# Pacing the Pool engine's token scatters against the shared-expert blocks

A Trainium2 kernel in raw Bass, reviewed for correctness before it was run.

## The reference

~~~python
import numpy as np
import jax
import jax.numpy as jnp
def _softmax(x, axis=-1):
    return jax.nn.softmax(x, axis=axis)
def _gelu(x):
    return jax.nn.gelu(x, approximate=True)
def _silu(x):
    return jax.nn.silu(x)
def _sigmoid(x):
    return jax.nn.sigmoid(x)
def _layernorm(x, axis=-1, eps=1e-05):
    m = jnp.mean(x, axis=axis, keepdims=True)
    v = jnp.var(x, axis=axis, keepdims=True)
    return (x - m) / jnp.sqrt(v + eps)
def _scatter_add(tgt, idx, src, axis=0):
    return tgt.at[idx].add(src)
def _segment_sum(src, seg, n):
    return jax.ops.segment_sum(src, seg, n)
kernel_name = 'mk_seq_preln_d1_jaxref_r4_b359d8'
def setup_inputs(seed: int=0):
    np.random.seed(seed)
    _w = jnp.asarray
    def _L0_attn_setup():
        import jax, jax.numpy as jnp
        import numpy as np
        import math
        N_HEAD = 16
        ROPE_BASE = 10000.0
        def _rope_as_in_source(x):
            B, H, T, hd = x.shape
            theta = 1.0 / ROPE_BASE ** (jnp.arange(0, hd, 2, dtype=jnp.float32) / hd)
            ang = jnp.arange(H, dtype=jnp.float32)[:, None] * theta[None, :]
            cos = jnp.cos(ang)[None, :, None, :]
            sin = jnp.sin(ang)[None, :, None, :]
            xr = x.reshape(B, H, T, hd // 2, 2)
            out = jnp.stack([xr[..., 0] * cos - xr[..., 1] * sin, xr[..., 1] * cos + xr[..., 0] * sin], axis=-1)
            return out.reshape(B, H, T, hd)
        key = jax.random.key(seed)
        ks = jax.random.split(key, 5)
        B, T, C = (2, 512, 256)
        s = 0.02
        return {'x': jax.random.normal(ks[0], (B, T, C), dtype=jnp.float32), 'W_attn': jax.random.normal(ks[1], (C, 3 * C), dtype=jnp.float32) * s, 'b_attn': jnp.zeros((3 * C,), dtype=jnp.float32), 'W_proj': jax.random.normal(ks[2], (C, C), dtype=jnp.float32) * s, 'b_proj': jnp.zeros((C,), dtype=jnp.float32)}
    _L0_attn_in = _L0_attn_setup()
    def _L0_ffn_setup():
        import jax, jax.numpy as jnp
        import numpy as np
        EPS = 1e-05
        LN_EPS = 1e-05
        NUM_EXPERTS = 8
        TOP_K = 2
        HIDDEN = 256
        INTER = 512
        def _swiglu(x, wg, wu, wd):
            return jax.nn.silu(x @ wg) * (x @ wu) @ wd
        key = jax.random.key(seed)
        ks = jax.random.split(key, 10)
        B, S, H, I, E = (8, 1024, HIDDEN, INTER, NUM_EXPERTS)
        std_h = 1.0 / np.sqrt(H)
        std_i = 1.0 / np.sqrt(I)
        return {'x': jax.random.normal(ks[0], (B, S, H), dtype=jnp.float32), 'ln_scale': jnp.ones((H,), dtype=jnp.float32), 'ln_bias': jnp.zeros((H,), dtype=jnp.float32), 'gate_w': jax.random.normal(ks[1], (E, H), dtype=jnp.float32) * 0.01, 'Wg': jax.random.normal(ks[2], (E, H, I), dtype=jnp.float32) * std_h, 'Wu': jax.random.normal(ks[3], (E, H, I), dtype=jnp.float32) * std_h, 'Wd': jax.random.normal(ks[4], (E, I, H), dtype=jnp.float32) * std_i, 'sWg': jax.random.normal(ks[5], (H, I), dtype=jnp.float32) * std_h, 'sWu': jax.random.normal(ks[6], (H, I), dtype=jnp.float32) * std_h, 'sWd': jax.random.normal(ks[7], (I, H), dtype=jnp.float32) * std_i}
    _L0_ffn_in = _L0_ffn_setup()
    _d = {'L0_attn_x': _L0_attn_in['x'], 'L0_attn_W_attn': _L0_attn_in['W_attn'], 'L0_attn_b_attn': _L0_attn_in['b_attn'], 'L0_attn_W_proj': _L0_attn_in['W_proj'], 'L0_attn_b_proj': _L0_attn_in['b_proj'], 'L0_ffn_ln_scale': _L0_ffn_in['ln_scale'], 'L0_ffn_ln_bias': _L0_ffn_in['ln_bias'], 'L0_ffn_gate_w': _L0_ffn_in['gate_w'], 'L0_ffn_Wg': _L0_ffn_in['Wg'], 'L0_ffn_Wu': _L0_ffn_in['Wu'], 'L0_ffn_Wd': _L0_ffn_in['Wd'], 'L0_ffn_sWg': _L0_ffn_in['sWg'], 'L0_ffn_sWu': _L0_ffn_in['sWu'], 'L0_ffn_sWd': _L0_ffn_in['sWd']}
    _x0 = _d['L0_attn_x']
    _d['L0_attn_x'] = jax.random.normal(jax.random.fold_in(jax.random.key(seed), 1), (16, 512, 256), dtype=_x0.dtype)
    del _x0
    return _d
def reference(L0_attn_x, L0_attn_W_attn, L0_attn_b_attn, L0_attn_W_proj, L0_attn_b_proj, L0_ffn_ln_scale, L0_ffn_ln_bias, L0_ffn_gate_w, L0_ffn_Wg, L0_ffn_Wu, L0_ffn_Wd, L0_ffn_sWg, L0_ffn_sWu, L0_ffn_sWd):
    def _L0_attn_ref(x, W_attn, b_attn, W_proj, b_proj):
        import jax, jax.numpy as jnp
        import numpy as np
        import math
        N_HEAD = 16
        ROPE_BASE = 10000.0
        def _rope_as_in_source(x):
            B, H, T, hd = x.shape
            theta = 1.0 / ROPE_BASE ** (jnp.arange(0, hd, 2, dtype=jnp.float32) / hd)
            ang = jnp.arange(H, dtype=jnp.float32)[:, None] * theta[None, :]
            cos = jnp.cos(ang)[None, :, None, :]
            sin = jnp.sin(ang)[None, :, None, :]
            xr = x.reshape(B, H, T, hd // 2, 2)
            out = jnp.stack([xr[..., 0] * cos - xr[..., 1] * sin, xr[..., 1] * cos + xr[..., 0] * sin], axis=-1)
            return out.reshape(B, H, T, hd)
        B, T, C = x.shape
        H = N_HEAD
        hd = C // H
        qkv = x @ W_attn + b_attn
        q, k, v = jnp.split(qkv, 3, axis=2)
        q = q.reshape(B, T, H, hd).transpose(0, 2, 1, 3)
        k = k.reshape(B, T, H, hd).transpose(0, 2, 1, 3)
        v = v.reshape(B, T, H, hd).transpose(0, 2, 1, 3)
        q = _rope_as_in_source(q)
        k = _rope_as_in_source(k)
        att = jnp.einsum('bhqd,bhkd->bhqk', q, k) * (1.0 / math.sqrt(hd))
        causal = jnp.tril(jnp.ones((T, T), dtype=bool))
        att = jnp.where(causal[None, None, :, :], att, -jnp.inf)
        att = jax.nn.softmax(att, axis=-1)
        y = jnp.einsum('bhqk,bhkd->bhqd', att, v)
        y = y.transpose(0, 2, 1, 3).reshape(B, T, C)
        return y @ W_proj + b_proj
    def _L0_ffn_ref(x, ln_scale, ln_bias, gate_w, Wg, Wu, Wd, sWg, sWu, sWd):
        import jax, jax.numpy as jnp
        import numpy as np
        EPS = 1e-05
        LN_EPS = 1e-05
        NUM_EXPERTS = 8
        TOP_K = 2
        HIDDEN = 256
        INTER = 512
        def _swiglu(x, wg, wu, wd):
            return jax.nn.silu(x @ wg) * (x @ wu) @ wd
        B, S, H = x.shape
        xf = x.reshape(-1, H)
        mu = jnp.mean(xf, axis=-1, keepdims=True)
        var = jnp.var(xf, axis=-1, keepdims=True)
        xn = (xf - mu) * jax.lax.rsqrt(var + LN_EPS) * ln_scale + ln_bias
        logits = xn @ gate_w.T
        probs = jax.nn.softmax(logits, axis=-1)
        tk_probs, tk_idx = jax.lax.top_k(probs, TOP_K)
        tk_probs = tk_probs / (jnp.sum(tk_probs, axis=-1, keepdims=True) + EPS)
        onehot = tk_idx[..., None] == jnp.arange(NUM_EXPERTS)[None, None, :]
        w = jnp.sum(tk_probs[..., None] * onehot.astype(tk_probs.dtype), axis=1)
        out = _swiglu(xf, sWg, sWu, sWd)
        for e in range(NUM_EXPERTS):
            out = out + w[:, e:e + 1] * _swiglu(xf, Wg[e], Wu[e], Wd[e])
        return out.reshape(B, S, H)
    x = L0_attn_x
    x = x + _L0_attn_ref(_layernorm(x, axis=-1), L0_attn_W_attn, L0_attn_b_attn, L0_attn_W_proj, L0_attn_b_proj)
    x = x + _L0_ffn_ref(_layernorm(x, axis=-1), L0_ffn_ln_scale, L0_ffn_ln_bias, L0_ffn_gate_w, L0_ffn_Wg, L0_ffn_Wu, L0_ffn_Wd, L0_ffn_sWg, L0_ffn_sWu, L0_ffn_sWd)
    return x
_drawn_inputs = setup_inputs
def setup_inputs(seed=0):
    import zlib
    import numpy as np
    out = dict(_drawn_inputs(seed))
    spreads = {'L0_attn_b_attn': (0.0, 0.1),
     'L0_attn_b_proj': (0.0, 0.1),
     'L0_ffn_ln_scale': (1.0, 0.2),
     'L0_ffn_ln_bias': (0.0, 0.1)}
    factors = {}
    for name, (base, spread) in spreads.items():
        noise = np.random.default_rng([zlib.crc32(name.encode()), seed]).standard_normal(out[name].shape)
        drawn = base * np.exp(spread * noise) if base else spread * noise
        out[name] = jnp.asarray(drawn.astype(out[name].dtype))
    for name, factor in factors.items():
        out[name] = (out[name] * factor).astype(out[name].dtype)
    return out
~~~

## The kernel before

This version passed the check below.

Parts that the change does not touch are left out, as marked.

~~~python
from contextlib import ExitStack
import numpy as np
import concourse.bass as bass
from concourse import mybir
F32 = mybir.dt.float32
F32R = mybir.dt.float32r
F16 = mybir.dt.float16
BF16 = mybir.dt.bfloat16
I32 = mybir.dt.int32
ALU = mybir.AluOpType
ACT = mybir.ActivationFunctionType
AX_X = mybir.AxisListType.X
RMAX = bass.bass_isa.ReduceOp.max
P = 128
BEFORE_MAX = 47
EPS = 1e-5
X_SCALE = 2048.0
SHIFT_UNIT = 32768.0
MASKED = -1e30
ROWS_AHEAD = 4
GATHERED = 8
class Count:
# ... lines 23 to 30 left out
def build(nc, x, w_attn, b_attn, w_proj, b_proj, ln_scale, ln_bias, gate_w, Wg, Wu, Wd, sWg, sWu, sWd, rope, out):
    NTOK, C = x.shape
    T = 512
    NB = NTOK // T
    NT = T // P
    H = 16
    HD = C // H
    GH = 4
    NG = H // GH
    UN = 5
    LOADS = 12 * 16
    MROWS = 4 * 16
    KR = 48
    E = Wg.shape[0]
    HID = Wg.shape[2]
    TILES = NTOK // P
    BLOCKS = (2 * NTOK + E * (P - 1)) // P
    BLOCKS += BLOCKS % 2
    DBL = NTOK // P
    SINGLE = BLOCKS - 2 * DBL
    UNITS = DBL + SINGLE
    assert SINGLE >= E and DBL % 2 == 0
    CC, HC = C // P, HID // P
    WG, WU, WD = 0, 2 * CC * HID, 4 * CC * HID
    SLOT = 4 * CC * HID + 2 * HC * C
    def scratch(name, shape, dt):
        return nc.dram_tensor(name, shape, dt, kind="Internal").ap()
# ... lines 58 to 64 left out
    with ExitStack() as ctx:
        def sb(name, shape, dt):
            return ctx.enter_context(nc.sbuf_tensor(name, shape, dt))
        ctx_a = ctx.enter_context(ExitStack())
        def sb_a(name, shape, dt):
            return ctx_a.enter_context(nc.sbuf_tensor(name, shape, dt))
        def sem(name):
            return ctx.enter_context(nc.semaphore(name))
        pair_s = ctx.enter_context(nc.psum_tensor("pair_s", [P, 2, 512], F32))
        pair_t = ctx.enter_context(nc.psum_tensor("pair_t", [P, 2, 512], F32))
        bank = [pair_s[:, 0], pair_s[:, 1], pair_t[:, 0], pair_t[:, 1]]
        bank += [ctx.enter_context(nc.psum_tensor(f"bank{i}", [P, 512], F32)) for i in range(4, 8)]
# ... lines 77 to 136 left out
        x1 = sb_a("x1", [P, 2, 2, C], F32)
        st6b = sb_a("st6b", [P, 2, 6], F32)
        mvb = sb_a("mvb", [P, 2, 2], F32)
        rstdb = sb_a("rstdb", [P, 2], F32)
        xf = sb_a("xf", [P, 2, C], F32)
        xhl = sb_a("xhl", [P, 2, 2, 2, C], F16)
        ctx_a.close()
        wbuf = sb("wbuf", [P, (E + 1) * SLOT], F16)
        wraw = wbuf[:].bitcast(F32).rearrange("p (s n) -> p s n", s=E + 1)
        xrow = sb("xrow", [P, GATHERED, 2 * C], F16)
        xt = sb("xt", [P, 2, 2 * CC, P], F16)
        sg = sb("sg", [P, 2, HID], F32)
        hb = sb("hb", [P, HID], F32)
        hth = sb("hth", [P, HC, P], F16)
        htl = sb("htl", [P, HC, P], F16)
        xt2 = sb("xt2", [P, 2, 2 * CC, 2 * P], F16)
        hb2 = early[:, 0:2 * HID].rearrange("p (h n) -> p h n", h=2)
        hth2, htl2 = (early[:, 2 * HID * k:2 * HID * (k + 1)].bitcast(F16).rearrange(
            "p (a c n) -> p a c n", a=2, c=HC) for k in (1, 2))
        ysb = sb("ysb", [P, ROWS_AHEAD, C], F32)
        x1t = sb("x1t", [P, 2, C], F32)
        spare = wbuf[:, (E - 1) * SLOT:]
        lrow = spare[:, 0:4 * 4 * 2 * C].rearrange("p (a t n) -> p a t n", a=4, t=4)
        xtl = spare[:, 4 * 4 * 2 * C:4 * 4 * 2 * C + 2 * 2 * 2 * CC * P].rearrange(
            "p (a t c n) -> p a t c n", a=2, t=2, c=2 * CC)
        zero_h = sb("zero_h", [P, 2 * C], F16)
        ones_b = sb("ones_b", [P, P], BF16)
        before_b = sb("before_b", [P, P], BF16)
        rvar = sb("rvar", [P, 2, TILES], F32)
        rhalf = sb("rhalf", [P, TILES], F32)
        lg = sb("lg", [P, TILES, E], F32)
        lg2 = sb("lg2", [P, TILES, E], F32)
        tmp = sb("tmp", [P, TILES, E], F32)
        oh = sb("oh", [P, 2, TILES, E], F32)
        sel = sb("sel", [P, TILES, E], BF16)
        m12 = sb("m12", [P, 4, TILES], F32)
        rw = sb("rw", [P, 6, TILES], F32)
        iota_e = sb("iota_e", [P, E], F32)
        iota_j = sb("iota_j", [P, TILES], F32)
        iota_u = sb("iota_u", [1, UNITS], F32)
        iota_s = sb("iota_s", [1, SINGLE], F32)
        incl = sb("incl", [P, E, TILES], F32)
        zeros = sb("zeros", [P, TILES], F32)
        nblk = sb("nblk", [P, 10, E], F32)
        one_from = sb("one_from", [P, 1], F32)
        slot_f = sb("slot_f", [P, 2, TILES], F32)
        slot_i = sb("slot_i", [P, 2, TILES], I32)
        row_i = sb("row_i", [P, 3, 2, TILES], I32)
        dest_i = sb("dest_i", [P, TILES, 2], I32)
        tok_w = sb("tok_w", [P, TILES, 2, 2], I32)
        tok_rows = sb("tok_rows", [P, BLOCKS, 2], I32)
        no_tok = sb("no_tok", [P, BLOCKS, 2], I32)
        row_w = sb("row_w", [P, BLOCKS], F32)
        unit_cmp = sb("unit_cmp", [1, UNITS, E - 1], F32)
        unit_f = sb("unit_f", [1, UNITS], F32)
        unit_off = sb("unit_off", [1, UNITS], I32)
        one_cmp = sb("one_cmp", [1, SINGLE, E - 1], F32)
        one_f = sb("one_f", [1, 3, SINGLE], F32)
        spilt = sb("spilt", [1, 1], F32)
        dbl_new = sb("dbl_new", [1, DBL, E - 1], F32)
        dbl_first = sb("dbl_first", [1, DBL], F32)
        blk_f = sb("blk_f", [1, DBL, 2], F32)
        blk_turn = sb("blk_turn", [1, 2 * DBL], F32)
        blk_wait = sb("blk_wait", [1, 2 * DBL], I32)
        ps_g, ps_u, ps_h, ps_x, ps_z, ps_l = bank[0], bank[1], bank[2], bank[3], bank[4], bank[5]
        ps_x16 = ps_x[:].bitcast(F16)
        ps_lx = [bank[k][:].bitcast(F16) for k in (6, 7)]
        ps_r = bank[6:8]
        ps_gate, ps_up, ps_down = (bank[0], bank[2]), (bank[1], bank[5]), (bank[4], bank[6])
        names = ("k_filled const_in w_in x_in0 x_in1 res_in ops0 ops1 qks0 qks1 "
                 "pool_const attn_w qk_topped biascols scales_done "
                 "xn_done shift_done xnT_in xh_done xl_done qk_in qkh_done qkl_done v_in v_done "
                 "s_in max_done m_in m_done mrow_in t_in exp_done sel_done pv_in o_done "
                 "ot_in y_done yT_in yT_done pr_in x1_done xb_done "
                 "var_done rstd_done varb_done rstdb_done xf_done hi_done lo_done "
                 "x1_out0 x1_out1 xhl_out0 xhl_out1 dve_link pool_link "
                 "shw_in shsplit_done misc_in bconst row_in0 row_in1 rowg0 rowg1 rowg2 rowg3 rowg4 rowg5 rowg6 rowg7 x1t_in0 x1t_in1 w_exp "
                 "xT_in xt_done g_in sg_done u_in h_done hT_in hh_done hl_done yp_in y_out "
                 "y_st0 y_st1 lg_in top_in topped wmax_done whi_done wlo_done gprep gsum "
                 "stats_taken x1_taken route_var route_rstd exp_in exp_out sel_ready ranks_in slots_done "
                 "zero_st scattered0 scattered1 scattered2 rows_in blk_done added0 added1 added2 added3 spare_st "
                 "lrow_in0 lrow_in1 lrow_in2 lrow_in3 lxT_in lxt_done0 lxt_done1 row_w_done "
                 "weights_done pool_passed sp_passed dve_passed").split()
        S = {n: sem(n) for n in names}
        ops_in = [S["ops0"], S["ops1"]]
        qk_stored = [S["qks0"], S["qks1"]]
        x_loaded = [S["x_in0"], S["x_in1"]]
        x1_stored = [S["x1_out0"], S["x1_out1"]]
        xhl_stored = [S["xhl_out0"], S["xhl_out1"]]
        XN_BANK, QK_BANK, V_BANK = (ps_q, ps_y), (ps_s[0], ps_s[1], ps_o, ps_q), ps_t
        EXP_AT, RANKS_AT = 15, 16
        LAG, MAXIMA, M_ROWS, M_SP, O_OUT = 8, 0, 1, 2, 3
        MIX = (0, 2, 2, 3)
        XN_T, XN_HIGH, XN_LOW = ((0, 1), (0, 2)), ((0, 1), (0, 2)), ((0, 1), (0, 3))
        QK, QK_HIGH = ((0, 4), (1, 4), (2, 4), (3, 1)), ((1, 0), (2, 0), (3, 0), (3, 4))
        QK_LOW = ((1, 0), (2, 0), (3, 0), (0, 1))
        V_PROJ, V_PROJ_B, VALUES = ((1, 2), (2, 1)), ((1, 3), (2, 1)), ((1, 3), (2, 3))
        QK_STORE, QK_LOAD = ((2, 3), (0, 2)), ((2, 3), (0, 3))
        STATS, VARIANCE, RSTD, SHIFT = ((1, 0), (1, 2)), (1, 4), (1, 4), (2, 1)
        NORMALISE = ((2, 2), (2, 3), (2, 3), (3, 3))
        O_T = ((1, 4), (2, 2), (3, 2), (0, 1))
        DIVIDE = ((2, 1), (2, 2), (3, 2), (0, 2))
        Y_T, Y_OUT = ((2, 3), (0, 3)), ((3, 1), (0, 4))
        PROJ, PROJ_B = ((3, 3), (1, 1)), ((3, 4), (1, 1))
        X_BIAS = ((1, 4), (3, 2), (3, 2), (3, 2))
        X1, X1_STATS, X1_VARIANCE = ((3, 4), (1, 1)), ((0, 0), (1, 2)), ((0, 4), (2, 4))
        RSTD_B, ROWS = ((0, 4), (3, 0)), ((1, 3), (3, 1))
        HIGH, LOW = ((1, 4), (3, 1)), ((2, 0), (3, 3))
        XRES, ROWS_OUT = (1, 2), ((2, 1), (3, 4))
        PREP_MAX, PREP_TOP, PREP_SCALE, PREP_SUM = (0, 4), (1, 0), (1, 1), (1, 1)
        PREP_HIGH, PREP_LOW = ((1, 2), (1, 3), (1, 4)), ((1, 3), (1, 4), (2, 0))
        def head_lag(table, j):
            return 0 if table[j] >= O_T[0] else 1
        def half_lag(j, *tables):
            lag, before = head_lag(PROJ_B, j), PROJ_B[j]
            for table in tables:
                lag += table[j] < before
                before = table[j]
            assert lag < 2
            return lag
        STEPS = (X1, X1_STATS, X1_VARIANCE, RSTD_B, ROWS, HIGH, LOW, ROWS_OUT)
        def heads_here(at, table, b, prev, prev2):
            return [(j, b - 1 - head_lag(table, j)) for j in range(len(table))
                    if table[j] == at and (prev2 if head_lag(table, j) else prev)]
        def halves_here(at, table, b, prev, prev2):
            before = STEPS[:[table is t for t in STEPS].index(True) + 1]
            return [(j, b - 1 - half_lag(j, *before)) for j in range(2)
                    if table[j] == at and (prev2 if half_lag(j, *before) else prev)]
        def batches(engine, body):
            full = dict(cur=True, prev=True, prev2=True, nxt=True, nxt2=True)
            body(0, 0, **{**full, "prev": False, "prev2": False})
            body(1, 1, **{**full, "prev2": False})
            body(2, 0, **full)
            for b in range(3, NB - 3):
                body(b, b % 2, **full)
            body(NB - 3, 1, **full)
            body(NB - 2, 0, **{**full, "nxt2": False})
            body(NB - 1, 1, **{**full, "nxt2": False, "nxt": False})
            body(NB, 0, cur=False, prev=True, prev2=True, nxt=False, nxt2=False)
            body(NB + 1, 1, cur=False, prev=False, prev2=True, nxt=False, nxt2=False)
        row_loaded = [S["row_in0"], S["row_in1"]]
        row_gathered = [S[f"rowg{k}"] for k in range(GATHERED)]
        y_added = [S[f"added{k}"] for k in range(ROWS_AHEAD)]
        y_stored = [S["y_st0"], S["y_st1"]]
        x1_loaded = [S["x1t_in0"], S["x1t_in1"]]
        scattered = [S[f"scattered{k}"] for k in range(3)]
        lrow_loaded = [S[f"lrow_in{k}"] for k in range(4)]
        LQ = TILES // 4
        LOGITS_END = LQ // 2
        ROUTE_END = 22
        MAX_END = ROUTE_END + 3 * E
        SPLIT_AT = TILES - 2 * E
        LOADS_AT = ROUTE_END - 3 * (E // 2)
        N_SH = TILES
        N_ALL = TILES + BLOCKS
        def shared_blocks(engine, body, beside=None, first=None, second=None, middle=None, link=None, links=0):
            for n in range(4):
                body(n, n % 2, n // 2, n > 0, True)
            with engine.Fori(2, LOGITS_END // 2) as i:
                for k in range(2):
                    body(2 * i + k, k, i, True, True)
            for n in range(LOGITS_END, ROUTE_END):
                body(n, n % 2, n // 2, True, False)
                if beside:
                    beside(n)
            before = link.n if link else 0
            with engine.Fori(0, E // 2) as i:
                if link:
                    link.base = i * links
                for k in range(6):
                    body(6 * i + (ROUTE_END + k), k % 2, 3 * i + (ROUTE_END + k) // 2, True, False)
                    if first:
                        first(2 * i + k // 3, k % 3)
            if link:
                assert link.n - before == links, link.n - before
                link.base, link.n = 0, before + E // 2 * links
            for n in range(MAX_END, SPLIT_AT):
                body(n, n % 2, n // 2, True, False)
            if middle:
                middle()
            pieces = ((0, 1), (2,), (3, 4), (5,))
# ... lines 318 to 360 left out
        MATS = ((WG, CC * HID), (WU, CC * HID), (WD, HC * C))
        block = ctx.enter_context(nc.Block())
        @block.sync
        def _(sp):
            def load_x(b, par):
                sp.dma_start(x_in[:, par], xv[b]).then_inc(x_loaded[par], 16)
            def store_qk(n, par, j):
                sp.wait_ge(S["qkl_done"], 4 * n + 2 * j + 2)
                sp.sem_inc(S["sp_passed"], 1)
                if some(LOADS * (n - 1)):
                    sp.wait_ge(ops_in[j], LOADS * (n - 1))
                    sp.sem_inc(S["sp_passed"], 1)
                for part, rows in enumerate((qkh, qkl)):
                    sp.dma_start(qk_d[par, part, 2 * j:2 * j + 2].rearrange("i p t -> p i t"),
                                 rows[:, 2 * j:2 * j + 2, :]).then_inc(qk_stored[j], 16)
            def load_qk(n, par, j, third, a):
                if third == a == 0:
                    sp.wait_ge(qk_stored[j], 32 * n + 32)
                    sp.sem_inc(S["sp_passed"], 1)
                    if some(UN * (4 * (n - 2) + 2 * j + 2)):
                        sp.wait_ge(S["t_in"], UN * (4 * (n - 2) + 2 * j + 2))
                        sp.sem_inc(S["sp_passed"], 1)
                row = 64 * a + HD * third
                for op, i, part in ((q_op, 2 * j, third == 2), (k_op, 2 * j + 1, third == 1)):
                    heads = qk_d[par, int(part), i].rearrange("(c a d) t -> a d c t", a=2, d=HD)
                    sp.dma_start(op[row:row + HD, par, 4 * j:4 * j + 4, :], heads[a]).then_inc(ops_in[j], 16)
            def load_shift(G, par, g):
                sp.wait_ge(S["m_done"], G + 1)
                sp.sem_inc(S["sp_passed"], 1)
                for h in range(GH):
                    row = 64 * (h % 2) + KR
# ... lines 392 to 415 left out
            def store_half(b, j):
                sp.wait_ge(S["lo_done"], 2 * b + j + 1)
                sp.sem_inc(S["sp_passed"], 1)
                sp.dma_start(x1v[b, j], x1[:, j]).then_inc(x1_stored[j], 16)
                sp.dma_start(xhlv[b, j], xhl[:, j].rearrange("p t s c -> p t (s c)")
                             ).then_inc(xhl_stored[j], 16)
            def body(b, par, cur, prev, prev2, nxt, nxt2):
                if nxt2:
                    sp.wait_ge(S["xn_done"], b + 1)
                    sp.sem_inc(S["sp_passed"], 1)
                    load_x(b + 2, par)
                for g in range(NG):
                    G = 4 * b + g
                    has1 = (cur or g < 1) and (prev or g >= 1)
                    for s in range(UN):
# ... lines 431 to 441 left out
                        if prev and (g, s) == XRES:
                            if some(2 * (b - 1)):
                                sp.wait_ge(S["x1_done"], 2 * (b - 1))
                                sp.sem_inc(S["sp_passed"], 1)
                            sp.dma_start(xres[:], xv[b - 1]).then_inc(S["res_in"], 16)
                        for j, bp in halves_here((g, s), ROWS_OUT, b, prev, prev2):
# ... lines 448 to 452 left out
            def rows(n, par):
                if some(n - 1):
                    sp.wait_ge(S["xT_in"], n - 1)
                    sp.sem_inc(S["sp_passed"], 1)
                sp.dma_start(xrow[:, par], xhl_d[bass.ds(n * P, P), :]).then_inc(row_loaded[par], 16)
            def residual_rows(n, par):
                if some(n - 1):
                    sp.wait_ge(S["y_out"], n - 1)
                    sp.sem_inc(S["sp_passed"], 1)
                sp.dma_start(x1t[:, par], x1_d[bass.ds(n * P, P), :]).then_inc(x1_loaded[par], 16)
            def logit_rows(q, buf):
                if some(2 * q - 6):
                    sp.wait_ge(S["lxT_in"], 2 * q - 6)
                    sp.sem_inc(S["sp_passed"], 1)
                sp.dma_start(lrow[:, buf], xhl_d[bass.ds(q * 4 * P, 4 * P), :].rearrange("(t p) n -> p t n", p=P)
                             ).then_inc(lrow_loaded[buf], 16)
# ... lines 469 to 480 left out
            def body(n, par, half, prev, with_logits):
# ... lines 482 to 485 left out
                if prev:
                    sp.wait_ge(S["y_out"], n)
                    sp.sem_inc(S["sp_passed"], 1)
                    sp.dma_start(out[bass.ds((n - 1) * P, P), :], ysb[:, 1 - par]).then_inc(y_stored[1 - par], 16)
                if with_logits:
                    logit_rows(2 * n + 4, 2 * par)
                    logit_rows(2 * n + 5, 2 * par + 1)
            def load_matrix(e, k):
                if some(48 * e + 16 * k):
                    sp.wait_ge(S["w_exp"], 48 * e + 16 * k)
                    sp.sem_inc(S["sp_passed"], 1)
                (off, n), src = MATS[k], (Wg, Wu, Wd)[k]
                dst = wraw[:, bass.ds(e + 1, 1), off // 2:off // 2 + n]
# ... lines 499 to 528 left out
            n = TILES - 1
            sp.wait_ge(S["y_out"], n + 1)
            sp.dma_start(out[n * P:(n + 1) * P, :], ysb[:, n % 2]).then_inc(y_stored[n % 2], 16)
        @block.gpsimd
        def _(pool):
# ... lines 534 to 545 left out
            for half in range(2):
# ... lines 547 to 560 left out
                link.link(pool, nc.gpsimd.affine_select(
                    out=pick[rows, 1, 64:127], in_=pick[rows, 1, 64:127], compare_op=ALU.not_equal, fill=1.0, base=0,
                    pattern=[[-1, 63]], channel_multiplier=1))
            nc.gpsimd.sem_inc(S["pool_const"], 1)
            pool.wait_ge(S["pool_const"], 3)
            def input_rstd(n):
                pool.wait_ge(S["var_done"], n + 1)
                pool.sem_inc(S["pool_passed"], 1)
                nc.gpsimd.tensor_tensor(rstd[:], mv[:, :, 1], neghalf[:], ALU.pow).then_inc(S["rstd_done"], 1)
            input_rstd(0)
            pool.wait_ge(S["attn_w"], 1)
            nc.gpsimd.partition_all_reduce(qk_top[:], qk_max[:], P, RMAX).then_inc(S["qk_topped"], 1)
            input_rstd(1)
            def residual_rstd(bp, j):
                pool.wait_ge(S["varb_done"], 2 * bp + j + 1)
                pool.sem_inc(S["pool_passed"], 1)
                nc.gpsimd.tensor_tensor(rstdb[:], mvb[:, :, 1], neghalf[:, 0:2],
                                        ALU.pow).then_inc(S["rstdb_done"], 1)
            def select(G, u, half):
                pool.wait_ge(S["exp_done"], UN * G + u + 1)
                pool.sem_inc(S["pool_passed"], 1)
                bankv = prob[:, half, u]
                if u < 2:
                    blocks = [bankv[:, :, 0:P]]
                elif u < 4:
                    blocks = [bankv[:, :, 0:P], bankv[:, :, 384:512]]
                else:
                    blocks = [bankv.rearrange("p a (s n) -> p (a s) n", n=P)[:, 0:8:2, :]]
                for v in blocks:
                    last = nc.gpsimd.affine_select(out=v, in_=v, compare_op=ALU.is_ge, fill=0.0, base=0,
                                                   pattern=[[0, v.shape[1]], [1, P]], channel_multiplier=-1)
                last.then_inc(S["sel_done"], 1)
            def body(b, par, cur, prev, prev2, nxt, nxt2):
                for g in range(NG):
                    G = 4 * b + g
                    has1 = (cur or g < 1) and (prev or g >= 1)
                    has2 = (cur or g < 2) and (prev or g >= 2)
                    for s in range(UN):
                        if s >= LAG - UN and has1:
                            select(G - 1, s + UN - LAG, (g - 1) % 2)
                        elif s < LAG - UN and has2:
                            select(G - 2, s + 2 * UN - LAG, g % 2)
                        if prev:
                            for t in range(NT):
                                if (g, s) == X_BIAS[t]:
                                    if t == 0:
                                        pool.wait_ge(S["const_in"], 48)
                                        pool.wait_ge(S["res_in"], 16 * b)
                                        pool.sem_inc(S["pool_passed"], 1)
                                    last = nc.gpsimd.tensor_tensor(xres[:, t], xres[:, t], bpb[:], ALU.add)
                                    if t == NT - 1:
                                        last.then_inc(S["xb_done"], 1)
                        if nxt2:
                            if (g, s) == RSTD:
                                input_rstd(b + 2)
                        for j, bp in halves_here((g, s), RSTD_B, b, prev, prev2):
                            residual_rstd(bp, j)
                        if not cur and prev and (g, s) == PREP_TOP:
                            pool.wait_ge(S["gprep"], 1)
                            nc.gpsimd.partition_all_reduce(top[:, 1:3, :], top[:, 1:3, :], P, RMAX
                                                           ).then_inc(S["topped"], 1)
            batches(pool, body)
            pool.wait_ge(S["lo_done"], 2 * NB)
            for stored in (*x1_stored, *xhl_stored):
                pool.wait_ge(stored, 16 * NB)
            nc.gpsimd.memset(rhalf[:], -0.5)
            nc.gpsimd.memset(zero_h[:], 0.0)
            nc.gpsimd.memset(no_tok[:, :, 1], 0)
            nc.gpsimd.iota(no_tok[:, :, 0], [[0, BLOCKS]], base=NTOK, channel_multiplier=1).then_inc(S["bconst"], 1)
            nc.gpsimd.memset(ones_b[:], 1.0)
            nc.gpsimd.memset(zeros[:], 0.0)
            nc.gpsimd.iota(iota_e[:], [[1, E]], base=0, channel_multiplier=0, allow_small_or_imprecise_dtypes=True)
            nc.gpsimd.iota(iota_j[:], [[P, TILES]], base=0, channel_multiplier=0,
                           allow_small_or_imprecise_dtypes=True)
            for k in range(2):
                nc.gpsimd.iota(tok_w[:, :, k, 0], [[P, TILES]], base=0, channel_multiplier=1)
            link.link(pool, nc.gpsimd.memset(before_b[:], 1.0))
            link.link(pool, nc.gpsimd.affine_select(out=before_b[:], in_=before_b[:], compare_op=ALU.is_gt,
                                                    fill=0.0, base=0, pattern=[[1, P]], channel_multiplier=-1))
            nc.gpsimd.iota(blk_turn[:], [[16, 2 * DBL // ROWS_AHEAD], [0, ROWS_AHEAD]], base=0, channel_multiplier=0,
                           allow_small_or_imprecise_dtypes=True)
            nc.gpsimd.iota(iota_s[:], [[1, SINGLE]], base=0, channel_multiplier=0,
                           allow_small_or_imprecise_dtypes=True)
            nc.gpsimd.iota(iota_u[:, DBL:], [[1, SINGLE // 2], [0, 2]], base=DBL, channel_multiplier=0,
                           allow_small_or_imprecise_dtypes=True)
            nc.gpsimd.iota(iota_u[:, 0:DBL], [[1, DBL]], base=0, channel_multiplier=0,
                           allow_small_or_imprecise_dtypes=True).then_inc(S["bconst"], 1)
            pool.wait_ge(S["bconst"], 2)
            pool.wait_ge(S["route_var"], 1)
            nc.gpsimd.tensor_tensor(rvar[:, 1], rvar[:, 0], rhalf[:], ALU.pow).then_inc(S["route_rstd"], 1)
            pool.wait_ge(S["zero_st"], 16)
            pool.wait_ge(S["slots_done"], 1)
            pool.wait_ge(S["weights_done"], 1)
            def scatter(t):
                if t > 2:
                    pool.wait_ge(scattered[t % 3], 32 * (t // 3))
                    pool.sem_inc(S["pool_passed"], 1)
                for k in range(2):
                    pool.indirect_dma_start(
                        out=tok_d, out_offset=bass.IndirectOffsetOnAxis(ap=dest_i[:, t, k:k + 1], axis=0),
                        in_=tok_w[:, t, k, :], in_offset=None).then_inc(scattered[t % 3], 16)
            for t in range(BEFORE_MAX):
                scatter(t)
            pool.wait_ge(S["wmax_done"], 3 * E)
            nc.gpsimd.partition_all_reduce(top[:, 0, 0:3], run3[:], P, RMAX).then_inc(S["topped"], 1)
            for t in range(BEFORE_MAX, TILES):
                scatter(t)
            pool.wait_ge(S["rows_in"], 16)
            pool.wait_ge(S["spare_st"], 32)
            pool.wait_ge(S["blk_done"], 1)
            def gather(k):
                used = N_SH + k - GATHERED + 1
                pool.wait_ge(S["xT_in"], max(used, N_SH))
                pool.sem_inc(S["pool_passed"], 1)
                pool.indirect_dma_start(
                    out=xrow[:, k % GATHERED], out_offset=None, in_=xhl_d,
                    in_offset=bass.IndirectOffsetOnAxis(ap=tok_rows[:, k, 0:1], axis=0),
                ).then_inc(row_gathered[k % GATHERED], 16)
            def add(k):
                if k > 1:
                    pool.wait_ge(y_added[(k - 2) % ROWS_AHEAD], 16 * ((k - 2) // ROWS_AHEAD) + 16)
                    pool.sem_inc(S["pool_passed"], 1)
                if k > 0:
                    before = 16 * ((k - 1) // ROWS_AHEAD) + 16
                    if ROWS_AHEAD < k < 2 * DBL:
                        before = pool.value_load(blk_wait[0:1, k - 1:k], min_val=16, max_val=16 * BLOCKS)
                    pool.wait_ge(y_added[(k - 1) % ROWS_AHEAD], before)
                    pool.sem_inc(S["pool_passed"], 1)
                pool.wait_ge(S["y_out"], N_SH + k + 1)
                pool.sem_inc(S["pool_passed"], 1)
                pool.indirect_dma_start(
                    out=out, out_offset=bass.IndirectOffsetOnAxis(ap=tok_rows[:, k, 0:1], axis=0),
                    in_=ysb[:, k % ROWS_AHEAD], in_offset=None, compute_op=ALU.add
                ).then_inc(y_added[k % ROWS_AHEAD], 16)
            for k in range(GATHERED):
                gather(k)
            for par in range(2):
                pool.wait_ge(y_stored[par], 16 * (TILES // 2))
            for k in range(0, BLOCKS, 2):
                for t in range(k, k + 2):
                    if t + GATHERED < BLOCKS:
                        gather(t + GATHERED)
                for t in range(k, k + 2):
                    add(t)
            for k in range(ROWS_AHEAD):
                pool.wait_ge(y_added[k], 16 * (BLOCKS // ROWS_AHEAD))
        @block.scalar
        def _(act):
            def normalise(n, par, t):
                if t == 0:
                    act.wait_ge(S["shift_done"], n + 1)
                    if some(2 * n):
                        act.wait_ge(S["xnT_in"], 2 * n)
                last = nc.scalar.activation(xn[:, t], x_in[:, par, t], ACT.Identity, bias=shift[:, t:t + 1],
                                            scale=rstd[:, t:t + 1])
                if t == NT - 1:
                    last.then_inc(S["xn_done"], 1)
            def xn_high(n, c, src=ps_q):
                act.wait_ge(S["xnT_in"], 2 * n + c + 1)
                if some(4 * n):
                    act.wait_ge(S["qk_in"], 4 * n)
                nc.scalar.copy(xh[:, c, :], src[:]).then_inc(S["xh_done"], 1)
            def qk_high(n, i, src=ps_q):
                act.wait_ge(S["qk_in"], 4 * n + i + 1)
                if some(32 * n):
                    act.wait_ge(qk_stored[i // 2], 32 * n)
                nc.scalar.activation(qkh[:, i, :], src[:], ACT.Identity,
                                     bias=bcol[:, i:i + 1]).then_inc(S["qkh_done"], 1)
            def prologue():
                act.wait_ge(S["pool_const"], 3)
                for t in range(NT):
                    normalise(0, 0, t)
                for c in range(2):
                    xn_high(0, c, XN_BANK[c])
                act.wait_ge(S["scales_done"], 1)
                for i in range(4):
                    qk_high(0, i, QK_BANK[i])
                for t in range(NT):
                    normalise(1, 1, t)
            prologue()
            exp_by = act.alloc_register("exp_by")
            act.reg_load(exp_by, exp_scale[0:1, 0:1].bitcast(I32))
            def exponentials(G, u, half):
                if u == 0 and some(G - 1):
                    act.wait_ge(S["pv_in"], G - 1)
# ... lines 746 to 761 left out
            def body(b, par, cur, prev, prev2, nxt, nxt2):
                for g in range(NG):
                    G = 4 * b + g
# ... lines 765 to 839 left out
            def beside(n):
                if n == EXP_AT:
                    act.wait_ge(S["exp_in"], 1)
                    nc.scalar.activation(tmp[:], tmp[:], ACT.Exp)
# ... lines 844 to 860 left out
            def result(k, t, slot, turn):
# ... lines 862 to 865 left out
                nc.scalar.activation(ysb[:, here], ps_down[t][:, 0:C], ACT.Copy,
                                     scale=row_w[:, bass.ds(k, 1)]).then_inc(S["y_out"], 1)
            def routed(u, first, slot, turn, sizes):
                par, (before, n, _) = slot_parity(u, slot), sizes
# ... lines 870 to 878 left out
        def _(dve):
# ... lines 880 to 889 left out
            def variance(n):
                dve.wait_ge(S["stats_taken"], n + 1)
                dve.sem_inc(S["dve_passed"], 1)
                for t in range(NT):
                    last = nc.vector.bn_aggr(mv[:, t], st6[:, t])
# ... lines 895 to 1019 left out
            def residual_variance(bp, j):
                dve.wait_ge(S["x1_taken"], 2 * bp + j + 1)
                dve.sem_inc(S["dve_passed"], 1)
                for t in range(2):
                    last = nc.vector.bn_aggr(mvb[:, t], st6b[:, t])
# ... lines 1025 to 1077 left out
            def body(b, par, cur, prev, prev2, nxt, nxt2):
                for g in range(NG):
                    G = 4 * b + g
# ... lines 1081 to 1123 left out
            V = nc.vector
# ... lines 1125 to 1269 left out
            def result(n, par, half):
# ... lines 1271 to 1274 left out
                nc.vector.scalar_tensor_tensor(out=ysb[:, par], in0=ps_z[:, 0:C], scalar=y_s[:, 1:2],
                                               in1=x1t[:, par], op0=ALU.mult, op1=ALU.add
                                               ).then_inc(S["y_out"], 1)
            def shared(n, par, half, prev, with_logits):
                if with_logits:
# ... lines 1280 to 1289 left out
            def first(e, k):
# ... lines 1291 to 1295 left out
                link.link(dve, nc.vector.tensor_tensor(run3[:, k:k + 1], run3[:, k:k + 1], top[:, 0, k:k + 1],
                                                       ALU.max))
                nc.vector.sem_inc(S["wmax_done"], 1)
            def second(e, k):
                off, n = MATS[k]
# ... lines 1301 to 1310 left out
            AFTER = {8: route_logits, 9: lambda: largest(0, lg), 10: lambda: one_hot(0),
# ... lines 1312 to 1352 left out
        def _(pe):
# ... lines 1354 to 1522 left out
            def body(b, par, cur, prev, prev2, nxt, nxt2):
                for g in range(NG):
                    G = 4 * b + g
# ... lines 1526 to 1621 left out
            def down(n, w):
                pe.wait_ge(S["hl_done"], n + 1)
                if some(n):
                    pe.wait_ge(S["y_out"], n)
                products(ps_z[:, 0:C], [((hth[:, k, :], htl[:, k, :]), weights(w, WD, k, C, HC * C))
                                        for k in range(HC)]).then_inc(S["yp_in"], 1)
# ... lines 1628 to 1653 left out
            def beside(n):
                if n == RANKS_AT:
                    pe.wait_ge(S["sel_ready"], 1)
                    flat = sel[:].rearrange("p t e -> p (t e)")
# ... lines 1658 to 1699 left out
            def unit_down(u, par, n, free, begin):
                pe.wait_ge(S["hl_done"], 2 * u + (N_SH + 2))
                pe.wait_ge(S["y_out"], free + N_SH)
                for t in range(n):
                    products(ps_down[t][:, 0:C],
# ... lines 1705 to 1727 left out
INPUTS = ["L0_attn_x", "L0_attn_W_attn", "L0_attn_b_attn", "L0_attn_W_proj", "L0_attn_b_proj",
          "L0_ffn_ln_scale", "L0_ffn_ln_bias", "L0_ffn_gate_w", "L0_ffn_Wg", "L0_ffn_Wu", "L0_ffn_Wd",
          "L0_ffn_sWg", "L0_ffn_sWu", "L0_ffn_sWd"]
def kernel(**inputs):
# ... lines 1732 to 1742 left out
    args = [nc.dram_tensor(n, a.shape, mybir.dt.from_np(a.dtype), kind="ExternalInput").ap()
            for n, a in arrays.items()]
    rows = arrays["in_L0_attn_x"].shape[0]
    out = nc.dram_tensor("out_x", (rows + P, shape[-1]), F32, kind="ExternalOutput").ap()
# ... lines 1747 to 1750 left out
~~~

## The change

The 64 steps of indirect scatters that write the routing table now follow the progress of the shared expert, where before the Pool queue issued them as fast as their own completions allowed. Each `scatter(t)` first waits until `y_out` shows a number of finished shared blocks, starting at `EXPERTS_AT` = 20 and rising by five blocks for every eight scatters. This spreads the small indirect DMAs over blocks 20 to 59, beside the weight loads and row traffic. The scatters still all finish before the routed blocks begin.

~~~diff
--- before.py
+++ after.py
@@ -223,9 +223,9 @@
         x_loaded = [S["x_in0"], S["x_in1"]]
         x1_stored = [S["x1_out0"], S["x1_out1"]]
         xhl_stored = [S["xhl_out0"], S["xhl_out1"]]
         XN_BANK, QK_BANK, V_BANK = (ps_q, ps_y), (ps_s[0], ps_s[1], ps_o, ps_q), ps_t
-        EXP_AT, RANKS_AT = 15, 16
+        EXP_AT, RANKS_AT, EXPERTS_AT = 15, 16, 20
         LAG, MAXIMA, M_ROWS, M_SP, O_OUT = 8, 0, 1, 2, 3
         MIX = (0, 2, 2, 3)
         XN_T, XN_HIGH, XN_LOW = ((0, 1), (0, 2)), ((0, 1), (0, 2)), ((0, 1), (0, 3))
         QK, QK_HIGH = ((0, 4), (1, 4), (2, 4), (3, 1)), ((1, 0), (2, 0), (3, 0), (3, 4))
@@ -651,8 +651,10 @@
             pool.wait_ge(S["zero_st"], 16)
             pool.wait_ge(S["slots_done"], 1)
             pool.wait_ge(S["weights_done"], 1)
             def scatter(t):
+                pool.wait_ge(S["y_out"], EXPERTS_AT + 5 * t // 8)
+                pool.sem_inc(S["pool_passed"], 1)
                 if t > 2:
                     pool.wait_ge(scattered[t % 3], 32 * (t // 3))
                     pool.sem_inc(S["pool_passed"], 1)
                 for k in range(2):
~~~

## The check

The check is the build for the chip, then a run in the instruction-level simulator with its race detector on. The run must end, and the outputs must be finite and agree with the reference within bounds. The ways it can end:

A. it passes
B. a data race: two accesses to the same memory (SBUF, PSUM or DRAM) that nothing orders, a PSUM bank conflict among them
C. a semaphore race: a wait that different increments can meet, or an increment or clear that is not ordered with a wait and can change what the wait sees
D. deadlock or hang: instructions wait on each other for ever, whether the build finds the cycle, the simulator stops, or the run times out
E. NaN or inf turns up in an output or on the way
F. wrong values: finite, but they differ from the reference by more than the check allows
G. a read of memory that was never written or still holds another tile's data, or an access out of bounds
H. the build refuses the kernel: no space, an operand or instruction that the hardware rules do not allow, or a check of the builder such as low-precision accumulation
I. the chip stops the program with an error

## The review, before the run

**Sizes.** The input has 8192 tokens, so `TILES` = 64. With E = 8, `BLOCKS` = 136, `DBL` = 64 and `SINGLE` = 8. `ROUTE_END` = 22, `MAX_END` = 46, `SPLIT_AT` = 48 and `BEFORE_MAX` = 47.

**What the change touches.** It adds one wait and one `pool_passed` increment per scatter. No buffer, address, dtype or DMA shape changes, and an added wait can only add order. The scatter sources and indices are still covered by `slots_done` and `weights_done`. Reuse of each `scattered[t % 3]` is still held by `32 * (t // 3)`. Data races, wrong values, NaN and unwritten reads are therefore unlikely to be new.

**Semaphore identity.** `y_out` is raised by VectorE for shared blocks 0 to 63, then by ScalarE's routed `result`. The largest new threshold is 20 + 315//8 = 59, inside the VectorE range. VectorE's increments come in program order, and ScalarE waits for the stores of all the shared blocks (`y_stored`) before its routed `result`, so no second source can meet these waits. `pool_passed` gains 64 increments, and no visible line waits on it.

**Start and end of the range.** `scatter(0)` needs `y_out` ≥ 20. Routing is VectorE work placed around blocks 8 to 21, and nothing visible before block 20 needs a scatter. `scatter(63)` needs 59, below 64. Gathers and adds follow all the scatters, as before. Both ends look safe if the shared blocks can advance freely.

**The middle: least trusted.** The Pool queue is in order, and the expert-weight maximum sits inside it:

`for t in range(BEFORE_MAX): scatter(t)`, then `pool.wait_ge(S["wmax_done"], 3 * E)`, then `partition_all_reduce(top[:, 0, 0:3], run3[:], ...)` with `.then_inc(S["topped"], 1)`.

Before the change, these 47 scatters depended only on their own DMAs, so the all-reduce always came. Now it also depends on shared-block progress:

- t = 44: 20 + 220//8 = 47.
- t = 45: 20 + 225//8 = 48.
- t = 46: 20 + 230//8 = 48.

So `topped` for the expert weights cannot rise until `y_out` = 48, that is, until the result of block 47 is out.

On the other side, `shared_blocks` runs `first` through block 45, runs bodies 46 and 47, and then calls `middle()`. The splits that follow need scales derived from `top`. `middle` is almost certainly the VectorE step that waits for `topped` and forms them. VectorE also produces `y_out`, so everything depends on its count on entering `middle()`.

If `shared(47)` issues `result(47)`, the count is 48. The wait is then met with no margin, and VectorE idles through two scatters and an all-reduce.

If the body is pipelined and issues `result(n - 1)`, the count is 47. Pool waits for 48 in `scatter(45)`, VectorE waits for `topped`, and `result(47)` lies behind that wait. This is a closed cycle.

The body of `shared` is hidden, but the visible code favours the lag. Every body receives `prev`, false only for n = 0. SP uses it to store block n − 1 with `ysb[:, 1 - par]` after `wait_ge(S["y_out"], n)`, and drains block 63 after the loop. A pipeline with a `prev` flag and no `nxt` flag finishes the previous block in the current body. `result(n, par, half)` also takes its own parity and half, as a lagged call would need. Issuing `result(n)` in body n would stall VectorE on `hh_done` and `yp_in` in every block.

The rate spreads 64 scatters over 40 blocks, while `BEFORE_MAX` was left unchanged. That suggests the all-reduce in the same queue was not recounted. With `BEFORE_MAX` = 44, the last scatter ahead of the reduce would be t = 43, needing only 46.

The Trainium skill's page on debugging hangs lists unsatisfiable semaphore waits as a first cause. This would be one, and it would be the same on every run.

**Chances.** A 0.29, B 0.02, C 0.03, D 0.61, E 0.005, F 0.015, G 0.01, H 0.015, I 0.005.

Forecast: D

## The result

The version deadlocked.

~~~text
DeadlockException: Deadlock detected!
simulate(): machine quiescent with 14 timeline(s) still parked — deadlock:
  core 0 I-13117: parked on SemWait { wait: SyncWait { sync_type: semaphore, id: 187, ant_name: Some("topped"), wait_mode: sem_ge_imm, wait_value: Some(2), wait_reg: None }, receive_overhead_ns: 7 }
  core 0 I-13119: parked on DeviceAcquire { device: Engine { engine: DVE, component: WAIT_STAGE }, role: OTHER, parts: DeviceParts { mask: 65535, mode: 0 } }
  core 0 I-13121: parked on DeviceAcquire { device: Engine { engine: DVE, component: WAIT_STAGE }, role: OTHER, parts: DeviceParts { mask: 65535, mode: 0 } }
  core 0 I-13123: parked on DeviceAcquire { device: Engine { engine: DVE, component: WAIT_STAGE }, role: OTHER, parts: DeviceParts { mask: 65535, mode: 0 } }
  core 0 I-13125: parked on DeviceAcquire { device: Engine { engine: DVE, component: WAIT_STAGE }, role: OTHER, parts: DeviceParts { mask: 65535, mode: 0 } }
  core 0 I-13126: parked on DeviceAcquire { device: Engine { engine: DVE, component: WAIT_STAGE }, role: OTHER, parts: DeviceParts { mask: 65535, mode: 0 } }
  core 0 I-13127: parked on DeviceAcquire { device: Engine { engine: DVE, component: WAIT_STAGE }, role: OTHER, parts: DeviceParts { mask: 65535, mode: 0 } }
  core 0 I-13129: parked on DeviceAcquire { device: Engine { engine: DVE, component: WAIT_STAGE }, role: OTHER, parts: DeviceParts { mask: 65535, mode: 0 } }
  core 0 I-13131: parked on DeviceAcquire { device: Engine { engine: DVE, component: WAIT_STAGE }, role: OTHER, parts: DeviceParts { mask: 65535, mode: 0 } }
  core 0 I-2150: parked on SemWait { wait: SyncWait { sync_type: semaphore, id: 182, ant_name: Some("y_out"), wait_mode: sem_ge_reg, wait_value: None, wait_reg: Some("SP_tmp_2147") }, receive_overhead_ns: 0 }
  core 0 I-23449: parked on SemWait { wait: SyncWait { sync_type: semaphore, id: 180, ant_name: Some("hl_done"), wait_mode: sem_ge_reg, wait_value: None, wait_reg: Some("PE_tmp_23407") }, receive_overhead_ns: 12 }
  core 0 I-30634: parked on SemWait { wait: SyncWait { sync_type: semaphore, id: 190, ant_name: Some("wlo_done"), wait_mode: sem_ge_reg, wait_value: None, wait_reg: Some("Activation_tmp_9295") }, receive_overhead_ns: 4 }
  core 0 I-4162: parked on SemWait { wait: SyncWait { sync_type: semaphore, id: 182, ant_name: Some("y_out"), wait_mode: sem_ge_imm, wait_value: Some(48), wait_reg: None }, receive_overhead_ns: 8 }
  Core 0: ACT waits for DVE, DVE waits for PL, PL waits for ACT.
  The program has branches, so an instruction said to be still to come may never run.
[cut]
~~~

## The repair

A later version passed the same check. Against the failing version:

~~~diff
--- before.py
+++ after.py
@@ -6,19 +6,19 @@
 F32R = mybir.dt.float32r
 F16 = mybir.dt.float16
 BF16 = mybir.dt.bfloat16
 I32 = mybir.dt.int32
 ALU = mybir.AluOpType
 ACT = mybir.ActivationFunctionType
 AX_X = mybir.AxisListType.X
 RMAX = bass.bass_isa.ReduceOp.max
 P = 128
-BEFORE_MAX = 47
+BEFORE_MAX = 40
 EPS = 1e-5
 X_SCALE = 2048.0
 SHIFT_UNIT = 32768.0
 MASKED = -1e30
 ROWS_AHEAD = 4
 GATHERED = 8
 class Count:
     def __init__(self, sem):
         self.sem, self.base, self.n = sem, 0, 0
~~~

## Why

The fault is the pairing of the new wait with the unchanged `BEFORE_MAX = 47`. `scatter(t)` now starts with `pool.wait_ge(S["y_out"], EXPERTS_AT + 5 * t // 8)`. Pool runs 47 scatters before it reaches `partition_all_reduce(top[:, 0, 0:3], run3[:], P, RMAX)`, whose `.then_inc(S["topped"], 1)` VectorE needs.

The thresholds near the end of that first loop are:
- t = 44: 20 + 220 // 8 = 47
- t = 45: 20 + 225 // 8 = 48
- t = 46: 20 + 230 // 8 = 48

**Pool, in code order.** The wait for 48 in `scatter(45)` comes first. After it come the rest of scatters 45 and 46, then the wait on `wmax_done`, then the all-reduce. The tool shows a wait on `y_out` with immediate value 48. Only the scatter wait on Pool fits: the waits of SP, PE and ACT are listed on registers named for those engines, and Pool's `add` asks for at least `N_SH + 1` = 65. Pool had passed the wait of t = 44, so `y_out` was at least 47. It was below 48, so it stood at exactly 47.

**VectorE, in code order.** Its front instruction waits for `topped` ≥ 2. One `topped` comes from the reduce at `PREP_TOP`, which runs once, in the tail body where `cur` is false and `prev` is true. The second is the `run3` reduce. Results for blocks 0 to 46 lie ahead of this wait. With `y_out` at 47 and VectorE stopped, `result(47)` can only lie behind it.

So VectorE waits for Pool's reduce. Pool's reduce is behind `scatter(45)`, which waits for a result that VectorE issues only after its own wait. In the version before, those scatters waited only on their own earlier DMAs, so the reduce came.

The other parked engines fit this. ACT waits on `wlo_done`, for which the tool names VectorE. PE waits on `hl_done`, and SP waits on `y_out`. The eight VectorE entries on `WAIT_STAGE` queue behind the front one.

The tool prints "PL waits for ACT" where the path above runs straight back to VectorE. ACT also raises `y_out`, in its routed `result`, but ACT is itself waiting for VectorE. Either path closes the cycle. Why the tool picked ACT is not settled; it warns that an instruction said to be still to come may never run.

**The repair.** The only changed line is `BEFORE_MAX = 40`. The last scatter ahead of the reduce is now t = 39, which needs 20 + 195 // 8 = 44. VectorE reached 47 in the failing run before it stopped on `topped`, so 44 is met without any help from the reduce. `wmax_done` is raised by `first`, which ends with block 45. The reduce then runs, VectorE goes on, and scatters 40 to 63 take thresholds 45 to 59 afterwards.

This is a cure: the dependency that closed the cycle is gone from Pool's order, and the pacing wait stays in every scatter. The reuse waits on `scattered[t % 3]` depend on t alone and are not affected. The other lines in the repair's hunk are context.

By the same count `BEFORE_MAX = 45` would be the largest value that avoids this cycle, since t = 44 needs 47 (not run).

The evidence does not give the block at which PE, ACT and SP stopped, because their waits show only a register. Nor does it show whether the pacing pays off in time.

## On a chip

It would hang on a chip as well: both waits are real semaphore waits in in-order engine streams, and no increment that either needs can be issued. This rests on the printed code, on the parked waits in the run and on the Trainium skill's "Debugging Trainium Hangs", which gives an unsatisfiable set of semaphore waits as a cause of kernel hangs; no chip run is shown.

## The review in hindsight

The forecast was right, and so was the cause. The step that decided it was reading Pool as one ordered queue and carrying the new threshold up to the reduce inside it: "So `topped` for the expert weights cannot rise until `y_out` = 48". The review then compared 48 with what VectorE can have issued before it needs `topped`.

The choice between 47 and 48 was inferred from signs of a lagged body: `prev` false only for n = 0, and SP's store of block n − 1 after `wait_ge(S["y_out"], n)`. The run confirms 47, since Pool passed t = 44 and stopped on 48.

The review described a cycle of VectorE and Pool. The tool's summary also runs through ACT, which the review did not put in the cycle; the cycle closes either way. The suggested `BEFORE_MAX` = 44 would meet the same condition with one scatter to spare (not run).

## What to carry to other kernels

When a wait is added to a step in an in-order queue, list everything later in that queue that another engine waits for, and check that the new wait can be met before that engine stops. Compute the highest threshold among the trips ahead of each such signal, and compare it with the number of increments the producer has issued by the time it waits for the signal. In a pipelined loop the result of block n may come out in the body of block n + 1, so one count can decide between progress and a hang. A constant that split the loop safely before the change must be counted again.
